# A change to a kernel

A Trainium2 kernel in raw Bass. Each change is traced through the code before it is run; then its result is given, and at the end why.

## The inputs

From the reference program:

~~~python
kernel_name = 'mk_adj_ffn_d1_adj_r2_8df035'
_drawn_inputs = setup_inputs
def setup_inputs(seed: int=0):
    np.random.seed(seed)
    _w = jnp.asarray
    def _rec_inputs():
        import jax
        import jax.numpy as jnp
        _gk = jax.random.key(seed)
        x = 4.136e-05 + 0.9999 * jax.random.normal(jax.random.fold_in(_gk, 1), (4096, 256), jnp.float32)
        _a = jax.random.bernoulli(jax.random.fold_in(_gk, 2), 0.000488281, (4096, 4096))
        _a = jnp.logical_or(_a, jnp.swapaxes(_a, -1, -2))
        _a = jnp.logical_or(_a, jnp.eye(4096, dtype=bool))
        _af = _a.astype(jnp.float32)
        adj = _af
        return (x, adj)
    x, adj = _rec_inputs()
    def _L0_gnn_setup():
        import jax, jax.numpy as jnp
        import numpy as np
        N = 8192
        D_IN = 256
        D_OUT = 256
        AVG_DEG = 32.0
        key = jax.random.key(seed)
        k1, k2, k3, k4 = jax.random.split(key, 4)
        p = AVG_DEG / N
        adjacency = (jax.random.uniform(k1, (N, N)) < p).astype(jnp.float32)
        adjacency = jnp.maximum(adjacency, adjacency.T)
        node_degree = jnp.sum(adjacency, axis=1, keepdims=True) + 1.0
        x = jax.random.normal(k2, (N, D_IN), dtype=jnp.float32)
        W = jax.random.normal(k3, (D_IN, D_OUT), dtype=jnp.float32) * (1.0 / np.sqrt(D_IN))
        b = jax.random.normal(k4, (D_OUT,), dtype=jnp.float32) * 0.01
        return {'x': x, 'adjacency': adjacency, 'node_degree': node_degree, 'W': W, 'b': b}
    _L0_gnn_all = _L0_gnn_setup()
    _L0_gnn_in = {k: v for k, v in _L0_gnn_all.items() if k in ('W', 'b')}
    del _L0_gnn_all
    def _L0_ffn_setup():
        import jax, jax.numpy as jnp
        import numpy as np
        IN_DIM = 256
        HID = 512
        E = 16
        TOPK = 2
        key = jax.random.key(seed)
        ks = jax.random.split(key, 8)
        s = 0.02
        x = jax.random.normal(ks[0], (4, 1024, IN_DIM), dtype=jnp.float32)
        Wr = jax.random.normal(ks[1], (IN_DIM, E), dtype=jnp.float32) * s
        br = jnp.zeros((E,), dtype=jnp.float32)
        W1 = jax.random.normal(ks[2], (E, IN_DIM, HID), dtype=jnp.float32) * s
        b1 = jnp.zeros((E, HID), dtype=jnp.float32)
        W2 = jax.random.normal(ks[3], (E, HID, IN_DIM), dtype=jnp.float32) * s
        b2 = jnp.zeros((E, IN_DIM), dtype=jnp.float32)
        return {'x': x, 'Wr': Wr, 'br': br, 'W1': W1, 'b1': b1, 'W2': W2, 'b2': b2}
    _L0_ffn_all = _L0_ffn_setup()
    _L0_ffn_in = {k: v for k, v in _L0_ffn_all.items() if k in ('Wr', 'br', 'W1', 'b1', 'W2', 'b2')}
    del _L0_ffn_all
    return {'x': x, 'adj': adj, 'L0_gnn_W': _L0_gnn_in['W'], 'L0_gnn_b': _L0_gnn_in['b'], 'L0_ffn_Wr': _L0_ffn_in['Wr'], 'L0_ffn_br': _L0_ffn_in['br'], 'L0_ffn_W1': _L0_ffn_in['W1'], 'L0_ffn_b1': _L0_ffn_in['b1'], 'L0_ffn_W2': _L0_ffn_in['W2'], 'L0_ffn_b2': _L0_ffn_in['b2']}
def setup_inputs(seed=0):
    import zlib
    import numpy as np
    out = dict(_drawn_inputs(seed))
    spreads = {'L0_ffn_br': (0.0, 0.287), 'L0_ffn_b1': (0.0, 0.8), 'L0_ffn_b2': (0.0, 0.272)}
    factors = {'L0_gnn_b': 8.0}
    for name, (base, spread) in spreads.items():
        noise = np.random.default_rng([zlib.crc32(name.encode()), seed]).standard_normal(out[name].shape)
        drawn = base * np.exp(spread * noise) if base else spread * noise
        out[name] = jnp.asarray(drawn.astype(out[name].dtype))
    for name, factor in factors.items():
        out[name] = (out[name] * factor).astype(out[name].dtype)
    return out
~~~

## The kernel

This version passes the check below. Parts that the changes do not touch are left out, as marked.

~~~python
from contextlib import ExitStack
import numpy as np
import concourse.bass as bass
from concourse import mybir
ALU = mybir.AluOpType
ACT = mybir.ActivationFunctionType
AX_X = mybir.AxisListType.X
F32 = mybir.dt.float32
F16 = mybir.dt.float16
I32 = mybir.dt.int32
U32 = mybir.dt.uint32
P = 128
N = 4096
D = 256
E = 16
H = 512
TOPK = 2
T = N // P
DC = D // P
HC = H // P
CH = 4
CW = N // CH
JC = CW // P
# ... lines 24 to 30 stand in the diff
TURN = 2
Q = 4
PQ = P // Q
RUN = 4
WE = 2 * (DC * H + HC * D)
EARLY = E // 2
G = 2 * CH
GRAPH = 4
XC = CH
XT = T // XC
HW = D + 2
EPS = 1e-5
CAP = N
# ... lines 44 to 47 left out
ROOM = CAP + P
PLACES = E * ROOM + P
RW = 272
SX = 2.0 ** 11
SY = 2.0 ** 9
SW = 2.0 ** 8
SH = 2.0 ** 6
def build(nc, x, adj, gnn_W, gnn_b, Wr, br, W1, b1, W2, b2, out):
    ctx = ExitStack()
    def sb(name, shape, dt):
        return ctx.enter_context(nc.sbuf_tensor(name, shape, dt))
    def sem(name):
        return ctx.enter_context(nc.semaphore(name))
# ... lines 61 to 68 stand in the diff
        return e * WE + (2 * which + part) * DC * H
    abuf = sb("abuf", [P, AB * Q * CW], F16)
    arrived = abuf[:, :].rearrange("p (k a w) -> p k a w", k=AB, a=Q)
    b1all = abuf[:, :].bitcast(F32)
    hgs = sb("hgs", [P, 2, H], F32)
    at_xg = sb("at_xg", [P, 2 * U * RW], F16)
    at = at_xg[:, 0:CH * CW].rearrange("p (c w) -> p c w", c=CH)
    wst = sb("wst", [P, 2, DC * H], F32)
    hg = [hgs[:, k, :] for k in range(2)]
    feat = sb("feat", [P, 2, TOPK, RW], F32)
    xgT = feat[:, :, 0, 0:D].bitcast(F16)
    xseT = sb("xseT", [P, 2, D], F32)
    qs = xseT[:, 0, :]
    hh = xseT[:, :, :].bitcast(F16)
    hl = sb("hl", [P, 2, DC * D], F16)
    xg = [at_xg[:, k * 2 * RW:(k + 1) * 2 * RW].bitcast(F32) for k in range(U)]
    xg16 = [g[:, 0:D].bitcast(F16) for g in xg]
# ... lines 86 to 89 left out
    wg_arrival = orows[:, 4:6, :]
    gb = orows[:, 2, :]
    gbm = sb("gbm", [P, D], F16)
    gb_ones = sb("gb_ones", [P, P], F16)
    wr = sb("wr", [P, DC, E], F32)
    brb = sb("brb", [P, E], F32)
    b2s = orows[0:E, 6, :]
    b2l = orows[0:E, 3, :].bitcast(F16)[:, 0:D]
    b2hl = sb("b2hl", [P, D], F16)
    sel = sb("sel", [P, E], F16)
    id32 = sb("id32", [P, P], F32)
    id16 = sb("id16", [P, P], F16)
    before = sb("before", [P, P], F16)
    rest = sb("rest", [P, P], F16)
    ones16 = sb("ones16", [P, P], F16)
    iota_e = sb("iota_e", [P, E], F32)
    iota_p = sb("iota_p", [P, 1], F32)
    first_block = sb("first_block", [P, E], F32)
# ... lines 108 to 120 stand in the diff
    parts = [feat[:, k, :, 0:D].bitcast(F16).rearrange("p k (v d) -> p v k d", v=2) for k in range(2)]
    rowinfo = feat[:, :, :, D:D + 2]
    pad_at = sb("pad_at", [1, E], I32)
    warm = sb("warm", [P, 1], F32)
    base = [orows[:, 7 - k, :] for k in range(2)]
    deg = sb("deg", [P, 2], F32)
    bst = sb("bst", [P, 6], F32)
    mv = sb("mv", [P, 2], F32)
    vr = sb("vr", [P, 2], F32)
    bs = sb("bs", [P, 2], F32)
    lg = sb("lg", [P, E], F32)
    ex2 = sb("ex2", [P, 1], F32)
    p8 = sb("p8", [P, 8], F32)
    i8 = sb("i8", [P, 8], U32)
    sc = sb("sc", [P, 8], F32)
    i2 = sb("i2", [P, 2], F32)
    oh = sb("oh", [P, 2, 2, E], F32)
    msk = sb("msk", [P, 2, E], F16)
    run = sb("run", [P, E], F32)
    firsts = sb("firsts", [P, E], F16)
    junk = sb("junk", [P, 2, E], F32)
    posf = sb("posf", [P, 2], F32)
    posi = sb("posi", [P, 2, 2], I32)
    ids = sb("ids", [P, T], I32)
    cnt = sb("cnt", [P, E], F32)
    nblk = sb("nblk", [P, E], F32)
    cum = sb("cum", [P, E], F32)
    tbl = sb("tbl", [P, 8], F32)
# ... lines 149 to 155 stand in the diff
    ps_X = banks[1]
# ... lines 157 to 163 stand in the diff
    q_o = banks[6:8]
    S = {}
    def ev(name):
        if name not in S:
            S[name] = sem(name)
        return S[name]
    def after(eng, name, t):
        eng.wait_ge(ev(name), t + 1)
    def passed(eng):
        eng.sem_inc(ev("passed"), 1)
    CONSTANTS = 14
    base_out = [sem(f"base_out{k}") for k in range(2)]
    x_in = [sem(f"x_in{c}") for c in range(XC)]
# ... lines 177 to 188 left out
    x_v = x.rearrange("(b n q h) d -> b q n (h d)", b=Q, q=PQ, h=2)
    adj_v = adj.rearrange("(a n i h) (b c) -> n h b i a c", a=Q, i=PQ, h=2, b=Q)
    out_v = out.rearrange("(a n i h) d -> n h a i d", a=Q, i=PQ, h=2)
    def load_adj(eng, i, k, b):
        eng.dma_start(arrived[b * PQ:(b + 1) * PQ, k % AB, :, :],
                      adj_v[bass.ds(pair(i, k), 1), k % 2, b, :, :, :].rearrange("n i a c -> i (n a) c"))\
           .then_inc(a_in[k % AB], 16)
    def load_x(eng, c, b):
        eng.dma_start(xin[b * PQ:(b + 1) * PQ, c * XT:(c + 1) * XT, :].rearrange("p (n h) d -> p n (h d)", h=2),
                      x_v[b][:, c * XT // 2:(c + 1) * XT // 2, :]).then_inc(x_in[c], 16)
# ... lines 199 to 231 left out
    def staged(slot, which):
        return wst[:, slot, :].rearrange("p (c n) -> p c n", c=(DC, HC)[which])
# ... lines 234 to 240 left out
        return isinstance(q, int) and q == 0
    def is_block(at, q, r):
        return isinstance(at[0], int) and at == (q, r)
    def in_table(q, r):
        return blk(q, r) - U
    def write_pads(eng, which):
        eng.wait_ge(ev("counted_out"), 1)
        for e in range(*PADS[which]):
            at_place = eng.value_load(pad_at[0:1, e:e + 1], min_val=e * ROOM, max_val=e * ROOM + CAP)
            eng.dma_start(rows[bass.ds(at_place, P), :], pad[:, :]).then_inc(padded[which], 16)
    def after_pads(eng, which):
        first, end = PADS[which]
        eng.wait_ge(padded[which], 16 * (end - first))
# ... lines 254 to 262 stand in the diff
            sp.dma_start(dst, src).then_inc(ev("consts_in"), 16)
        for c in (2, 3):
            for b in QUEUE[0] + QUEUE[1]:
                load_x(sp, c, b)
        def store_base(i, k):
            after(sp, "base_made", tile(i, k))
            sp.dma_start(out_v[bass.ds(pair(i, k), 1), k % 2, :, :, :].rearrange("n a i d -> (n a) i d"), base[k % 2])\
              .then_inc(base_out[k % 2], 16)
        def load_b1():
            sp.wait_ge(ev("at_made"), T * CH)
            b1_v = b1.rearrange("(c e) h -> c (e h)", c=CH).unsqueeze(1)
            n = E * H // CH
            for c in range(CH):
                sp.dma_start(b1all[:, c * n:(c + 1) * n], b1_v[c].broadcast_to([P, n])).then_inc(ev("b1_in"), 16)
        def step(i, k):
# ... lines 278 to 282 left out
            if isinstance(t, int) and t == 0:
                sp.wait_ge(ev("b2_cut"), 1)
                after(sp, "b2_zeros", 0)
                sp.dma_start(b2hl[E:2 * E, :], b2l).then_inc(ev("b2_in"), 16)
            if k % 2 == 0 and is_(t, lambda t: t < T):
                which = k // 2
                if is_(i, lambda i: i >= 1):
                    sp.wait_ge(ev("w_cut"), i * 2 + which - 1)
                sp.dma_start(staged(which, which), w_dram(i, which)).then_inc(w_in[which], 16)
        over_tiles(sp, step)
        def load_block(q, r):
            if not isinstance(q, int) or q > 0:
                after_added(sp, q - 1, r)
            if fixed(q):
                row = r * ROOM
            else:
                passed(sp)
                row = sp.value_load(tab[0:1, bass.ds(in_table(q, r), 1)], min_val=0, max_val=PLACES - P)
            sp.dma_start(xg[r], rows[bass.ds(row, P), :]).then_inc(xg_in[r], 16)
        def load_late(j):
            sp.wait_ge(ev("w_cut"), 2 * EARLY + (j - 1 if j >= 2 else 0))
            sp.dma_start(staged(j % 2, j % 2), w_dram(EARLY + j // 2, j % 2)).then_inc(w_late[j % 2], 16)
        AHEAD = 4
        def bstep(q, r):
# ... lines 307 to 309 left out
            if is_block(nxt, 0, PADS[1][0]):
                after_pads(sp, 1)
            if is_block(nxt, 1, 0):
                after(sp, "table_made", 0)
                sp.wait_ge(ev("spare_pads"), 16)
                after_pads(sp, 2)
# ... lines 316 to 319 left out
        write_pads(sp, 0)
        for odd in (0, 1):
            sp.wait_ge(listed[odd], 16 * TOPK * T // 2)
        sp.wait_ge(ev("multiplied"), T * CH)
        after_pads(sp, 0)
        for r in range(AHEAD):
            load_block(0, r)
        over_blocks(sp, bstep)
        for b in (BLOCKS - 2, BLOCKS - 1):
            after_added(sp, *divmod(b, U))
    @block.tensor
    def _(pe):
# ... lines 332 to 338 left out
        def xf_T(s, odd):
# ... lines 340 to 342 left out
            for c in range(DC):
                mm = pe.transpose(ps_X[:, c * P:(c + 1) * P], xf[:, odd, c * P:(c + 1) * P], id32[:, :])
            mm.then_inc(ev("xf_T"), 1)
        def logits(r):
# ... lines 347 to 349 left out
            for c in range(DC):
                mm = pe.matmul(ps_S[:, 0:E], xfT[:, c * P:(c + 1) * P], wr[:, c, :], start=c == 0, stop=c == DC - 1)
            mm.then_inc(ev("logits"), 1)
        def rank(v, odd):
            after(pe, "mask_made", v)
            pe.matmul(ps_P[:, 0:E], before[:, :], msk[:, odd, :], start=False, stop=True, skip_group_check=True)\
              .then_inc(ev("ranked"), 1)
        def count(v, odd):
            after(pe, "place_read", v)
            pe.matmul(ps_P[:, 0:E], rest[:, :], msk[:, odd, :], start=False, stop=True, skip_group_check=True)\
              .then_inc(ev("counted"), 1)
        def own_parts(t):
            return [part.rearrange("p n d -> p (n d)")
                    for part in (yh[:, bass.ds(t, 1), 0:D], yl[:, bass.ds(t, 1), :])]
        def own_rows(t, odd):
            for part in own_parts(t):
                pe.matmul(ps_acc[odd][:, 0:D], id16[:, :], part, start=False, stop=False)
        def neighbours(odd, j):
            c = j // JC
            w = at[:, c, :].rearrange("p (n i h) -> p n h i", n=JC // 2, h=2)[:, j % JC // 2, j % 2, :]
            both = [lambda: pe.matmul(ps_acc[odd][:, 0:D + 1], w, yh[:, j, 0:D + 1],
                                      start=j == 0, stop=j == T - 1),
                    lambda: pe.matmul(ps_acc[odd][:, 0:D], w, yl[:, j, :], start=False, stop=False)]
            if j == T - 1:
                both.reverse()
            for product in both:
# ... lines 376 to 403 stand in the diff
                    after(pe, "y_low", j)
                    neighbours(0, j)
                    if j == JC:
                        own_rows(0, 0)
                        after(pe, "gb_cut", 0)
                        after(pe, "gb_ones", 0)
                        own_product(0)
        def step(i, k):
            t, odd = tile(i, k), k % 2
            s, r = t - 1, t - 2
            has_t = is_(t, lambda t: 1 <= t < T)
            has_s = is_(s, lambda s: 0 <= s < T)
            has_r = is_(r, lambda r: 0 <= r < T)
            for g in range(G):
# ... lines 418 to 421 left out
                        after(pe, "pooled", t - 2)
                if has_t:
                    for j in range(g * JC // 2, (g + 1) * JC // 2):
                        neighbours(odd, j)
                if g == 0 and has_t:
                    own_rows(t, odd)
                    own_product(t)
                if g == 4 and has_r:
                    rank(r, odd)
                if g == 5 and has_s:
                    xf_T(s, 1 - odd)
                if g == 6 and has_r:
# ... lines 434 to 442 stand in the diff
            landed(pe, xg_in, q, r)
            for c in range(2 * DC):
                mm = pe.transpose(q_x[r % 2][:, c * P:(c + 1) * P], xg16[r][:, c * P:(c + 1) * P], id16[:, :])
            mm.then_inc(ev("tokens_T"), 1)
        expert = {}
        def expert_of(q, r):
            if fixed(q):
                return r
            return pe.value_load(tab[0:1, bass.ds(in_table(q, r) + P, 1)], min_val=0, max_val=E - 1)
        def hidden(q, r):
            e = expert[r] = expert_of(q, r)
            pe.wait_ge(ev("w_cut"), e * 2 + 2)
            after(pe, "tokens_T_copied", blk(q, r))
            n = 0
            for c in range(DC):
                high = xgT[:, r % 2, c * P:(c + 1) * P]
                low = xgT[:, r % 2, D + c * P:D + (c + 1) * P]
                wh = wall[:, bass.ds(w_at(e, 0, 0) + c * H, H)]
                wl = wall[:, bass.ds(w_at(e, 0, 1) + c * H, H)]
                for a, w in ((high, wh), (high, wl), (low, wh)):
                    mm = pe.matmul(q_h[r % 2][:, :], a, w, start=n == 0, stop=n == 3 * DC - 1)
                    n += 1
            mm.then_inc(ev("hidden"), 1)
        def hidden_T(q, r):
            after(pe, "gelued", blk(q, r))
            for c in range(HC):
                mm = pe.transpose(q_g[r % 2][:, c * P:(c + 1) * P], hg[r % 2][:, c * P:(c + 1) * P], id32[:, :])
            mm.then_inc(ev("hidden_T"), 1)
        def expert_out(q, r):
# ... lines 472 to 477 left out
            for c in range(HC):
                high, low = hh[:, r % 2, c * P:(c + 1) * P], hl[:, r % 2, c * P:(c + 1) * P]
                wh = wall[:, bass.ds(w_at(e, 1, 0) + c * D, D)]
                wl = wall[:, bass.ds(w_at(e, 1, 1) + c * D, D)]
                for a, w in ((high, wh), (high, wl), (low, wh)):
                    mm = pe.matmul(q_o[r % 2][:, 0:D], a, w, start=False, stop=n == 3 * HC - 1)
                    n += 1
            mm.then_inc(ev("expert_out"), 1)
        pe.wait_ge(ev("table_step"), 14)
        for k, c in enumerate((3, 4)):
            mm = pe.matmul(ps_R[0:1, k * P:(k + 1) * P], tbl[:, c:c + 1], id32[:, :], start=True, stop=True)
        mm.then_inc(ev("table_T"), 1)
        after(pe, "earlier_ready", 0)
        pe.matmul(ps_S[0:1, 0:P], tbl[:, 5:6], id32[:, :], start=True, stop=True).then_inc(ev("earlier_T"), 1)
# ... lines 492 to 508 left out
    def _(act):
        def cut_high_weights(i, which):
            act.wait_ge(w_in[which], i * 16 + 16)
            n = DC * H
            act.activation(wall[:, bass.ds(w_at(i, which, 0), n)], wst[:, which, :], ACT.Copy, scale=SW)\
               .then_inc(ev("w_high"), 1)
        def copy_xf_T(r):
# ... lines 516 to 518 left out
            act.activation(xfT, ps_X[:, 0:D], ACT.Copy).then_inc(ev("xf_T_copied"), 1)
        def copy_own(t):
# ... lines 521 to 523 left out
            act.activation(qs, ps_Z[:, 0:D], ACT.Copy, scale=1.0 / SY).then_inc(ev("own_copied"), 1)
        def high_part(i, k):
# ... lines 526 to 529 left out
            act.activation(parts[k % 2][:, 0, :, :], xf_twice[k % 2], ACT.Copy)\
               .then_inc(ev("high_made"), 1)
        def place_numbers(i, k):
# ... lines 533 to 535 left out
                act.wait_ge(listed[k % 2], pair(i, k) * 16 * TOPK)
            act.activation(posi[:, k % 2, :], posf[:, :], ACT.Copy).then_inc(ev("placed"), 1)
        def make_base(i, k):
            r = tile(i, k)
            if is_(r, lambda r: r >= 2):
                act.wait_ge(base_out[k % 2], pair(i, k) * 16)
            if isinstance(r, int) and r < 2:
                act.wait_ge(ev("b2_in"), 16)
            after(act, "base_scale", r)
            after(act, "base_shift", r)
            act.activation(base[k % 2], x1, ACT.Identity, scale=bs[:, 0:1], bias=bs[:, 1:2]).then_inc(ev("base_made"), 1)
        def exps(v):
            after(act, "top_l", v)
# ... lines 549 to 580 stand in the diff
        act.activation(b2hl[0:E, :], b2s, ACT.Copy, scale=SW).then_inc(ev("b2_high"), 1)
        def step(i, k):
            t = tile(i, k)
            s, r = t - 1, t - 2
            has_s = is_(s, lambda s: 0 <= s < T)
            has_r = is_(r, lambda r: 0 <= r < T)
            if has_r:
                high_part(i, k - 2)
                exps(r)
            if is_(t, lambda t: t < T):
                copy_own(t)
            if has_s:
                make_base(i, k - 1)
# ... lines 594 to 600 left out
        act.activation(warm[:, :], mhalf[:, 0:1], ACT.Gelu).then_inc(ev("gelu_warm"), 1)
# ... lines 602 to 605 left out
        def cut_high_late(j):
            act.wait_ge(w_late[j % 2], j // 2 * 16 + 16)
            n = DC * H
            a = w_at(EARLY + j // 2, j % 2, 0)
            act.activation(wall[:, a:a + n], wst[:, j % 2, :], ACT.Copy, scale=SW).then_inc(ev("w_high"), 1)
# ... lines 611 to 613 left out
        def cut_high(q, r):
            after(act, "hidden_T", blk(q, r))
            if not isinstance(q, int) or blk(q, r) >= 2:
                after(act, "expert_out", blk(q, r) - 2)
            act.activation(hh[:, r % 2, :], q_g[r % 2][:, :], ACT.Copy, scale=SH).then_inc(ev("high_cut"), 1)
        def bstep(q, r):
            prev = shift(q, r, -1)
            if exists(q, r):
                gelu(q, r)
            if exists(*prev):
                cut_high(*prev)
            if late(q, r) is not None:
                cut_high_late(late(q, r))
        over_blocks(act, bstep)
# ... lines 628 to 657 stand in the diff
        def transpose_chunk(i, k, c):
            n = tile(i, k) * CH + c
            V.wait_ge(a_in[k % AB], (tile(i, k) - k % AB) * (16 * Q // AB) + 16 * Q)
            if is_(n, lambda n: n >= CH):
                V.wait_ge(ev("multiplied"), n - CH + 1)
            V.transpose(at[:, c, :].bitcast(I32).rearrange("p (n a i) -> p a n i", a=Q, i=PQ),
                        arrived[:, k % AB, :, c * CW // CH:(c + 1) * CW // CH].bitcast(I32)
                        .rearrange("p a (n q) -> p a n q", q=PQ))\
# ... lines 666 to 689 stand in the diff
        after(V, "b2_high", 0)
        V.scalar_tensor_tensor(out=b2l, in0=b2s, scalar=SW, in1=b2hl[0:E, :],
                               op0=ALU.mult, op1=ALU.subtract).then_inc(ev("b2_cut"), 1)
        def degree(s, odd):
            V.wait_ge(ev("multiplied"), s * CH + CH)
            V.tensor_scalar(deg[:, 0:1], ps_acc[odd][:, D:D + 1], 1.0, SY, ALU.max, ALU.mult).then_inc(ev("degree"), 1)
        def one_over_degree(s):
            after(V, "degree", s)
            V.reciprocal(deg[:, 1:2], deg[:, 0:1]).then_inc(ev("dinv"), 1)
        def pool_y(s, odd):
            after(V, "own_copied", s)
            after(V, "dinv", s)
            V.scalar_tensor_tensor(out=pooled[:, :], in0=ps_acc[odd][:, 0:D], scalar=deg[:, 1:2], in1=qs,
                                   op0=ALU.mult, op1=ALU.add).then_inc(ev("pooled"), 1)
        def residual(s):
# ... lines 705 to 707 left out
            V.scalar_tensor_tensor(out=x1, in0=pooled[:, :], scalar=0.0,
                                   in1=xin[:, bass.ds(s, 1), :].rearrange("p n d -> p (n d)"),
                                   op0=ALU.max, op1=ALU.add).then_inc(ev("x1_made"), 1)
        def x1_stats(s):
            after(V, "x1_made", s)
            V.bn_stats(bst[:, :], x1).then_inc(ev("x1_stats"), 1)
# ... lines 714 to 717 left out
        def x1_var(s):
            after(V, "x1_aggr", s)
            V.tensor_scalar(vr[:, 0:1], mv[:, 1:2], EPS, SX ** -2, ALU.add, ALU.mult).then_inc(ev("x1_var"), 1)
        def cut_low_weights(i, which):
            after(V, "w_high", i * 2 + which)
            n = DC * H
            V.scalar_tensor_tensor(out=wall[:, bass.ds(w_at(i, which, 1), n)], in0=wst[:, which, :], scalar=SW,
                                   in1=wall[:, bass.ds(w_at(i, which, 0), n)],
                                   op0=ALU.mult, op1=ALU.subtract).then_inc(ev("w_cut"), 1)
        def norm_x1(s, odd):
# ... lines 728 to 733 left out
            V.tensor_scalar(bs[:, 0:1], vr[:, 1:2], 1.0 / SX, 1.0, ALU.mult, ALU.add).then_inc(ev("base_scale"), 1)
            V.tensor_scalar(bs[:, 1:2], mv[:, 0:1], vr[:, 1:2], -1.0 / SX, ALU.mult, ALU.mult).then_inc(ev("base_shift"), 1)
            V.tensor_scalar(xf[:, odd, :], x1, mv[:, 0:1], vr[:, 1:2], ALU.subtract, ALU.mult)\
             .then_inc(ev("xf_made"), 1)
        def add_router_bias(r):
            after(V, "logits", r)
            V.scalar_tensor_tensor(out=lg[:, :], in0=ps_S[:, 0:E], scalar=1.0 / SX, in1=brb[:, :],
                                   op0=ALU.mult, op1=ALU.add).then_inc(ev("lg_made"), 1)
# ... lines 742 to 758 left out
        def mask(r, odd):
# ... lines 760 to 762 left out
            V.tensor_tensor(msk[:, odd, :], oh[:, odd, 0, :], oh[:, odd, 1, :], ALU.add).then_inc(ev("mask_made"), 1)
        def put_places(i, j):
            v, odd = tile(i, j), j % 2
            after(V, "ranked", v)
            V.tensor_tensor(junk[:, :, :], oh[:, odd, :, :], ps_P[:, 0:E].unsqueeze(1).broadcast_to([P, 2, E]), ALU.mult)\
             .then_inc(ev("place_read"), 1)
            after(V, "exps_made", v)
            V.tensor_scalar(sc[:, 0:1], ex2[:, :], 1.0, 1e-9, ALU.add, ALU.max).then_inc(ev("top_sum"), 1)
# ... lines 771 to 775 left out
            V.tensor_reduce(posf[:, :], junk[:, :, :], AX_X, ALU.add).then_inc(ev("place_sum"), 1)
# ... lines 777 to 781 left out
            V.tensor_scalar(rowinfo[:, odd, 0, 1:2], sc[:, 1:2], 1.0 / (SH * SW), None, ALU.mult)\
             .then_inc(ev("weight0_put"), 1)
            V.tensor_scalar(rowinfo[:, odd, 1, 1:2], ex2[:, :], sc[:, 1:2], 1.0 / (SH * SW), ALU.mult, ALU.mult)\
             .then_inc(ev("weight_put"), 1)
        V.wait_ge(ev("constants"), CONSTANTS)
        V.wait_ge(ev("consts_in"), 16 * len(consts))
        V.tensor_scalar(odd_p[:, :], iota_p[:, :], 0.5, -0.25, ALU.mult, ALU.add).then_inc(ev("odd_step"), 1)
        after(V, "odd_step", 0)
        V.tensor_scalar(odd_p[:, :], odd_p[:, :], 2.0 ** 23, None, ALU.add).then_inc(ev("odd_step"), 1)
        after(V, "odd_step", 1)
        V.tensor_scalar(odd_p[:, :], odd_p[:, :], 2.0 ** 23, -2.0, ALU.subtract, ALU.mult).then_inc(ev("odd_step"), 1)
        after(V, "odd_step", 2)
        V.tensor_scalar(odd_p[:, :], odd_p[:, :], iota_p[:, 0:1], None, ALU.add).then_inc(ev("odd_step"), 1)
# ... lines 795 to 841 left out
        V.tensor_copy(pad_at[:, :], ps_P[0:1, 0:E]).then_inc(ev("counted_out"), 1)
        V.tensor_copy(run[:, :], ps_P[:, 0:E]).then_inc(ev("run_copied"), 1)
        after(V, "run_copied", 0)
        V.tensor_scalar(cnt[:, :], run[:, :], P / 2 - 0.5, 1.0 / P, ALU.add, ALU.mult).then_inc(ev("table_step"), 1)
        V.wait_ge(ev("table_step"), 1)
        V.tensor_scalar(cnt[:, :], cnt[:, :], 2.0 ** 23, None, ALU.add).then_inc(ev("table_step"), 1)
        V.wait_ge(ev("table_step"), 2)
        V.scalar_tensor_tensor(out=nblk[:, :], in0=cnt[:, :], scalar=2.0 ** 23, in1=first_block[:, :],
                               op0=ALU.subtract, op1=ALU.subtract).then_inc(ev("table_step"), 1)
# ... lines 851 to 856 left out
        V.tensor_tensor(tmp3, tri, nblk[:, :].unsqueeze(1).broadcast_to([P, E, E]), ALU.mult)\
         .then_inc(ev("table_step"), 1)
        V.wait_ge(ev("table_step"), 5)
        V.tensor_reduce(cum[:, :], tmp3, AX_X, ALU.add).then_inc(ev("table_step"), 1)
# ... lines 861 to 863 left out
        V.tensor_reduce(tbl[:, 0:1], cum[:, :], AX_X, ALU.add).then_inc(ev("table_step"), 1)
        V.tensor_tensor_reduce(out=junk[:, 0, :], in0=cum[:, :], in1=nblk[:, :], scale=1.0, scalar=0.0,
                               op0=ALU.mult, op1=ALU.add, accum_out=tbl[:, 1:2]).then_inc(ev("table_step"), 1)
        V.wait_ge(ev("table_step"), 9)
        V.tensor_scalar(tbl[:, 4:5], tbl[:, 0:1], float(E - 1), None, ALU.min).then_inc(ev("table_step"), 1)
        V.tensor_scalar(tbl[:, 6:7], tbl[:, 0:1], float(EARLY), float(P), ALU.is_lt, ALU.mult)\
         .then_inc(ev("table_step"), 1)
        V.tensor_scalar(tbl[:, 2:3], iota_p[:, 0:1], tbl[:, 1:2], float(P), ALU.subtract, ALU.mult)\
         .then_inc(ev("table_step"), 1)
        V.wait_ge(ev("table_step"), 12)
        V.scalar_tensor_tensor(out=tbl[:, 3:4], in0=tbl[:, 0:1], scalar=float(ROOM), in1=tbl[:, 2:3],
                               op0=ALU.mult, op1=ALU.add).then_inc(ev("table_step"), 1)
        V.wait_ge(ev("table_step"), 13)
        V.tensor_scalar(tbl[:, 3:4], tbl[:, 3:4], tbl[:, 6:7], float(E * ROOM), ALU.add, ALU.min)\
# ... lines 878 to 880 left out
        V.tensor_scalar(tbl[:, 5:6], tbl[:, 1:2], odd_p[:, 0:1], 0.5, ALU.add, ALU.mult)\
         .then_inc(ev("earlier_step"), 1)
        after(V, "earlier_step", 0)
        V.tensor_scalar(tbl[:, 5:6], tbl[:, 5:6], -0.25, 2.0 ** 23, ALU.add, ALU.add).then_inc(ev("earlier_step"), 1)
        after(V, "earlier_step", 1)
        V.tensor_scalar(tbl[:, 5:6], tbl[:, 5:6], 2.0 ** 23, 16.0, ALU.subtract, ALU.mult)\
         .then_inc(ev("earlier_step"), 1)
        after(V, "earlier_step", 2)
        V.tensor_scalar(tbl[:, 5:6], tbl[:, 5:6], 16.0 * U / 2, None, ALU.add).then_inc(ev("earlier_ready"), 1)
# ... lines 890 to 907 left out
        def bias1(q, r, e):
# ... lines 909 to 911 left out
            V.scalar_tensor_tensor(out=hg[r % 2], in0=q_h[r % 2][:, :], scalar=1.0 / (SX * SW),
                                   in1=b1all[:, bass.ds(e * H, H)],
                                   op0=ALU.mult, op1=ALU.add).then_inc(ev("biased"), 1)
        def cut_low(q, r):
            after(V, "high_cut", blk(q, r))
            V.scalar_tensor_tensor(out=hl[:, r % 2, :], in0=q_g[r % 2][:, :], scalar=SH, in1=hh[:, r % 2, :],
                                   op0=ALU.mult, op1=ALU.subtract).then_inc(ev("low_cut"), 1)
        def weigh(q, r):
# ... lines 920 to 922 left out
            V.tensor_scalar(orow[r], q_o[r % 2][:, 0:D], info[r][:, 1:2].bitcast(F32), None, ALU.mult)\
             .then_inc(ev("weighted"), 1)
        def cut_low_late(j):
            after(V, "w_high", 2 * EARLY + j)
            n = DC * H
            a, b = w_at(EARLY + j // 2, j % 2, 0), w_at(EARLY + j // 2, j % 2, 1)
            V.scalar_tensor_tensor(out=wall[:, b:b + n], in0=wst[:, j % 2, :], scalar=SW, in1=wall[:, a:a + n],
                                   op0=ALU.mult, op1=ALU.subtract).then_inc(ev("w_cut"), 1)
# ... lines 931 to 934 left out
                e = expert_of(q, r)
            if exists(*nxt):
                copy_tokens_T(*nxt)
            if exists(q, r):
                bias1(q, r, e)
            if exists(*prev):
                cut_low(*prev)
            if exists(*prev2):
                weigh(*prev2)
            if late(q, r) is not None:
                cut_low_late(late(q, r))
        over_blocks(V, bstep)
# ... lines 947 to 959 stand in the diff
        L.affine_select(out=before[:, :], in_=ones16[:, :], compare_op=ALU.is_gt, fill=0.0, base=0,
                        pattern=[[1, P]], channel_multiplier=-1).then_inc(ev("constants"), 1)
        L.iota(iota_e[:, :], [[1, E]], base=0, channel_multiplier=0, allow_small_or_imprecise_dtypes=True)\
         .then_inc(ev("constants"), 1)
# ... lines 964 to 973 stand in the diff
         .then_inc(ev("p_run"), 1)
        after(L, "p_run", 0)
        L.affine_select(out=run[:, :], in_=run[:, :], compare_op=ALU.is_ge, fill=0.0, base=0,
                        pattern=[[0, E]], channel_multiplier=-1).then_inc(ev("p_run"), 1)
        after(L, "p_run", 1)
        L.tensor_copy(firsts[:, :], run[:, :]).then_inc(ev("constants"), 1)
        for half in (0, 1):
# ... lines 981 to 987 stand in the diff
        L.iota(pad[:, D:D + 1].bitcast(I32), [[0, 1]], base=N, channel_multiplier=1).then_inc(ev("pad_made"), 1)
        L.memset(sel[:, :], 0.0).then_inc(ev("sel_made"), 1)
        for k in range(2):
# ... lines 991 to 1011 stand in the diff
        L.memset(tri, 1.0).then_inc(ev("tri_ones"), 1)
        after(L, "tri_ones", 0)
        L.affine_select(out=tri, in_=tri, compare_op=ALU.is_ge, fill=0.0, base=0,
                        pattern=[[1, E], [-1, E]], channel_multiplier=0).then_inc(ev("tri_made"), 1)
        def more_adj(i, k):
            t = tile(i, k)
            if is_(t, lambda t: t >= AB):
                L.wait_ge(ev("at_made"), t * CH - (AB - 1) * CH)
            for b in range(Q):
                load_adj(L, i, k, b)
        def rstd1(s):
            after(L, "x1_var", s)
            L.tensor_tensor(vr[:, 1:2], vr[:, 0:1], mhalf[:, 0:1], ALU.pow).then_inc(ev("x1_rstd"), 1)
        def low_part(s, odd):
            after(L, "high_made", s)
            L.tensor_tensor(parts[odd][:, 1, :, :], xf_twice[odd], parts[odd][:, 0, :, :], ALU.subtract)\
# ... lines 1028 to 1052 left out
        def add_results(q, r):
# ... lines 1054 to 1063 left out
            L.indirect_dma_start(out, bass.IndirectOffsetOnAxis(ap=info[r][:, 0:1].bitcast(U32), axis=0),
                                 orow[r], None, bounds_check=N - 1, oob_is_err=False, compute_op=ALU.add)\
# ... lines 1066 to 1076 left out
def kernel(**inputs):
# ... lines 1078 to 1087 left out
    for i, (shape, dtype) in enumerate(_OUTS):
# ... lines 1089 to 1092 left out
    got = tuple(r.results[0][f"out_{i}_dram"] for i in range(len(_OUTS)))
    return got[0]
~~~

## The check

Each version is built for the chip and then run in the instruction-level simulator with its race detector on. The run must end, and the outputs must be finite and agree with the reference within bounds. A version can fail by a data race, a semaphore race, a deadlock, NaN or inf, wrong values, a read of memory that it has not written, or a refusal by the build. The simulator fills memory that was never written with NaN and refuses most reads of bytes that still belong to an earlier tile. The race detector takes semaphore waits and drains, with what follows from them, as order. Queue order serves between TensorE's matmuls and transposes, except in the row-tile case below; on another engine it does not order a compute instruction's write after an earlier compute instruction's read, whatever the distance. It also counts as data races, when nothing orders them, two engines on one PSUM bank and 32-partition quadrant, reads included; two matmuls from different row tiles of one tiling mode into one bank and quadrant; and two Pool instructions in which different Q7 cores both read or both write the same 16 partitions, the cores being counted from each operand's start partition. A wait on an engine's compute instruction covers its earlier compute instructions. Most reads of SBUF or PSUM bytes last written under another tensor's name are refused, padding included.

## Change 1, to the kernel above

~~~diff
--- before.py
+++ after.py
@@ -24,7 +24,8 @@
 AB = 4
 DEPTH = 2
 LAG = 6
-XR = 4
+GROUPS = ((0, 2), (2, 5), (5, 8)) + tuple((n, n + 4) for n in range(8, 32, 4))
+LEAD = 5
 SG = 2.0 ** 8
 QUEUE = ((0, 1), (2, 3))
 PADS = ((0, 4), (4, 8), (8, 16))
@@ -61,8 +62,8 @@
     rows = nc.dram_tensor("rows", (PLACES, RW), F32, kind="Internal").ap()
     wall = sb("wall", [P, EARLY * WE + 2 * T * D + T * (HW + D)], F16)
     xin = wall[:, EARLY * WE:EARLY * WE + 2 * T * D].bitcast(F32).rearrange("p (n d) -> p n d", d=D)
-    xn = wall[:, 0:2 * XR * D].bitcast(F32).rearrange("p (n d) -> p n d", d=D)
-    xnT = wall[:, 2 * XR * D:2 * (XR + 2) * D].bitcast(F32).rearrange("p (n d) -> p n d", d=D)
+    xT = wall[:, 0:4 * D].bitcast(F32).rearrange("p (n d) -> p n d", d=D)
+    one_dth = wall[:, 4 * D:4 * D + 2 * P].bitcast(F32)
     yparts = wall[:, EARLY * WE + 2 * T * D:].rearrange("p (n w) -> p n w", w=HW + D)
     yh, yl = yparts[:, :, 0:HW], yparts[:, :, HW:HW + D]
     def w_at(e, which, part):
@@ -108,13 +109,10 @@
     mhalf = sb("mhalf", [P, XT], F32)
     xf = sb("xf", [P, 2, D], F32)
     xf_twice = [xf[:, k, :].unsqueeze(1).broadcast_to([P, TOPK, D]) for k in range(2)]
-    mean = sb("mean", [P, T], F32)
     rstd = sb("rstd", [P, T], F32)
-    st6 = sb("st6", [P, XC, XT, 6], F32)
-    var8 = sb("var8", [P, XC, XT], F32)
-    dif8 = sb("dif8", [P, XT], F32)
-    minus = sb("minus", [P, T], F32)
-    shift0 = sb("shift0", [P, T], F32)
+    st6 = sb("st6", [P, T, 6], F32)
+    var = sb("var", [P, T], F32)
+    dif = sb("dif", [P, T], F32)
     pooled = sb("pooled", [P, D], F32)
     x1 = orows[:, 0, :]
     xfT = orows[:, 1, :]
@@ -149,7 +147,7 @@
     tab = pooled[0:1, :].bitcast(I32)
     earlier = xf[0:1, 0, 0:P].bitcast(I32)
     odd_p = sb("odd_p", [P, 1], F32)
-    tri = st6.rearrange("p c k s -> p (c k s)").bitcast(F16)[:, 0:E * E].rearrange("p (e f) -> p e f", f=E)
+    tri = st6.rearrange("p n s -> p (n s)").bitcast(F16)[:, 0:E * E].rearrange("p (e f) -> p e f", f=E)
     tmp3 = orows[:, 0, :].rearrange("p (e f) -> p e f", f=E)
     banks = [ctx.enter_context(nc.psum_tensor(f"bank{i}", [P, 512], F32)) for i in range(8)]
     ps_P = banks[0]
@@ -157,7 +155,8 @@
     ps_acc = banks[2:4]
     ps_Z, ps_S, ps_R = banks[5:8]
     ps_xT = (banks[4], banks[1])
-    ps_Y = (banks[6], banks[7])
+    ps_Y = (banks[6], banks[7], banks[3])
+    ps_mean = banks[5]
     q_x = [b[:, :].bitcast(F16) for b in banks[0:2]]
     q_h = banks[2:4]
     q_g = banks[4:6]
@@ -254,9 +253,9 @@
     block = ctx.enter_context(nc.Block())
     @block.sync
     def _(sp):
+        sp.dma_start(wg_arrival, gnn_W.rearrange("(c p) n -> p c n", p=P)).then_inc(ev("w_gnn_in"), 16)
         for b in QUEUE[0]:
             load_x(sp, 0, b)
-        sp.dma_start(wg_arrival, gnn_W.rearrange("(c p) n -> p c n", p=P)).then_inc(ev("w_gnn_in"), 16)
         for b in QUEUE[0]:
             load_x(sp, 1, b)
         for dst, src in consts:
@@ -376,28 +375,40 @@
                 mm = product()
             if (j + 1) % JC == 0:
                 mm.then_inc(ev("multiplied"), 1)
+        def column_means():
+            pe.wait_ge(ev("w_gnn_in"), 16)
+            after(pe, "one_dth", 0)
+            for c in range(DC):
+                mm = pe.matmul(ps_mean[:, 0:D], one_dth, wg_arrival[:, c, :], start=c == 0, stop=c == DC - 1)
+            mm.then_inc(ev("w_means"), 1)
         def x_T(n):
-            after(pe, "x_normed", n)
+            if n % XT == 0:
+                pe.wait_ge(x_in[n // XT], 16 * Q)
             if n >= 2:
                 after(pe, "x_T_copied", n - 2)
             for c in range(DC):
-                mm = pe.transpose(ps_xT[n % 2][:, c * P:(c + 1) * P], xn[:, n % XR, c * P:(c + 1) * P], id32[:, :])
+                mm = pe.transpose(ps_xT[n % 2][:, c * P:(c + 1) * P], xin[:, n, c * P:(c + 1) * P], id32[:, :])
             mm.then_inc(ev("x_T"), 1)
         def x_times_W(n):
             after(pe, "x_T_copied", n)
-            if n >= 2:
-                after(pe, "y_low", n - 2)
+            if n >= 3:
+                after(pe, "y_low", n - 3)
             for c in range(DC):
-                mm = pe.matmul(ps_Y[n % 2][:, 0:D], xnT[:, n % 2, c * P:(c + 1) * P], wg_arrival[:, c, :],
+                mm = pe.matmul(ps_Y[n % 3][:, 0:D], xT[:, n % 2, c * P:(c + 1) * P], wg_arrival[:, c, :],
                                start=c == 0, stop=c == DC - 1)
             mm.then_inc(ev("y_made"), 1)
         def first_tile():
             for n in range(T + LAG):
                 if n < T:
                     x_T(n)
+                if n == 1:
+                    after(pe, "w_centred", 0)
                 if 0 <= n - 1 < T:
                     x_times_W(n - 1)
                 j = n - LAG
+                if j == 0:
+                    pe.wait_ge(ev("constants"), CONSTANTS)
+                    pe.matmul(ps_P[:, 0:E], ones16[:, :], firsts[:, :], start=True, stop=True)
                 if j >= 0:
                     if j % JC == 0:
                         pe.wait_ge(ev("at_made"), j // JC + 1)
@@ -434,9 +445,8 @@
                     count(r, odd)
                 if g == 7 and has_s:
                     logits(s)
-        pe.wait_ge(ev("constants"), CONSTANTS)
-        pe.wait_ge(ev("w_gnn_in"), 16)
-        pe.matmul(ps_P[:, 0:E], ones16[:, :], firsts[:, :], start=True, stop=True)
+        column_means()
+        pe.wait_ge(ev("p_id32"), 2)
         first_tile()
         over_tiles(pe, step)
         def tokens_T(q, r):
@@ -549,32 +559,26 @@
             if is_(v, lambda v: v >= 1):
                 after(act, "weight_put", v - 1)
             act.activation(ex2[:, :], p8[:, 0:1], ACT.Exp, scale=-1.0, bias=p8[:, 1:2]).then_inc(ev("exps_made"), 1)
-        def normalize(n):
-            if n % XT == 0:
-                after(act, "x_shift", n // XT)
-            if n >= XR:
-                after(act, "x_T", n - XR)
-            act.activation(xn[:, n % XR, :], xin[:, n, :], ACT.Identity, scale=rstd[:, n:n + 1], bias=shift0[:, n:n + 1])\
-               .then_inc(ev("x_normed"), 1)
         def copy_x_T(n):
             after(act, "x_T", n)
             if n >= 2:
                 after(act, "y_made", n - 2)
-            act.activation(xnT[:, n % 2, :], ps_xT[n % 2][:, 0:D], ACT.Copy).then_inc(ev("x_T_copied"), 1)
+            act.activation(xT[:, n % 2, :], ps_xT[n % 2][:, 0:D], ACT.Copy).then_inc(ev("x_T_copied"), 1)
         def high_y(n):
+            for g, (first, _) in enumerate(GROUPS):
+                if n == first:
+                    after(act, "rstd_made", g)
             after(act, "y_made", n)
-            act.activation(yh[:, n, 0:D], ps_Y[n % 2][:, 0:D], ACT.Copy, scale=SY).then_inc(ev("y_high"), 1)
+            act.activation(yh[:, n, 0:D], ps_Y[n % 3][:, 0:D], ACT.Identity, scale=rstd[:, n:n + 1]).then_inc(ev("y_high"), 1)
         for c in (0, 1):
             for b in QUEUE[1]:
                 load_x(act, c, b)
-        for n in range(T + 2):
+        for n in range(T + 1):
             if n < T:
-                normalize(n)
+                copy_x_T(n)
             if 0 <= n - 1 < T:
-                copy_x_T(n - 1)
-            if 0 <= n - 2 < T:
-                high_y(n - 2)
-            if n == 2:
+                high_y(n - 1)
+            if n == T // 4:
                 act.wait_ge(ev("consts_in"), 16 * len(consts))
                 act.activation(gbm[:, :], gb, ACT.Copy, scale=SG).then_inc(ev("gb_high"), 1)
         after(act, "b2_zeros", 0)
@@ -628,30 +632,30 @@
     @block.vector
     def _(dve):
         V = dve
-        def stats_of(c, k):
-            if k == 0:
-                V.wait_ge(x_in[c], 16 * Q)
-            V.bn_stats(st6[:, c, k, :], xin[:, c * XT + k, :]).then_inc(ev("bn"), 1)
-        def stats(c):
-            after(V, "bn", c * XT + XT - 1)
-            m_e, m_o = st6[:, c, :, 1], st6[:, c, :, 4]
-            v_e, v_o = st6[:, c, :, 2], st6[:, c, :, 5]
-            V.tensor_tensor(mean[:, c * XT:(c + 1) * XT], m_e, m_o, ALU.add).then_inc(ev("mean_sum"), 1)
-            V.tensor_tensor(dif8[:, :], m_e, m_o, ALU.subtract).then_inc(ev("dif"), 1)
-            V.tensor_tensor(var8[:, c, :], v_e, v_o, ALU.add).then_inc(ev("var_sum"), 1)
-            after(V, "mean_sum", c)
-            V.tensor_scalar(minus[:, c * XT:(c + 1) * XT], mean[:, c * XT:(c + 1) * XT], -0.5, None, ALU.mult)\
-             .then_inc(ev("minus_made"), 1)
-            after(V, "minus_made", c)
-            after(V, "dif", c)
-            V.tensor_tensor(dif8[:, :], dif8[:, :], dif8[:, :], ALU.mult).then_inc(ev("dif2"), 1)
-            after(V, "dif2", c)
-            after(V, "var_sum", c)
-            V.scalar_tensor_tensor(out=var8[:, c, :], in0=dif8[:, :], scalar=D / 4.0, in1=var8[:, c, :],
-                                   op0=ALU.mult, op1=ALU.add).then_inc(ev("var_made"), 1)
-            after(V, "var_made", c)
-            V.tensor_scalar(var8[:, c, :], var8[:, c, :], 1.0 / D, EPS, ALU.mult, ALU.add)\
-             .then_inc(ev("var_ready"), 1)
+        def centre_W():
+            after(V, "w_means", 0)
+            for c in range(DC):
+                mm = V.tensor_tensor(wg_arrival[:, c, :], wg_arrival[:, c, :], ps_mean[:, 0:D], ALU.subtract)
+            mm.then_inc(ev("w_centred"), 1)
+        def stats_of(n):
+            if n % XT == 0:
+                V.wait_ge(x_in[n // XT], 16 * Q)
+            V.bn_stats(st6[:, n, :], xin[:, n, :]).then_inc(ev("bn"), 1)
+        def variance(g):
+            first, end = GROUPS[g]
+            cols = slice(first, end)
+            after(V, "bn", end - 1)
+            V.tensor_tensor(dif[:, cols], st6[:, cols, 1], st6[:, cols, 4], ALU.subtract).then_inc(ev("dif"), 1)
+            V.tensor_tensor(var[:, cols], st6[:, cols, 2], st6[:, cols, 5], ALU.add).then_inc(ev("var_sum"), 1)
+            after(V, "dif", g)
+            V.tensor_tensor(dif[:, cols], dif[:, cols], dif[:, cols], ALU.mult).then_inc(ev("dif2"), 1)
+            after(V, "var_sum", g)
+            V.tensor_scalar(var[:, cols], var[:, cols], 1.0 / D, EPS, ALU.mult, ALU.add).then_inc(ev("var_eps"), 1)
+            after(V, "dif2", g)
+            after(V, "var_eps", g)
+            V.scalar_tensor_tensor(out=var[:, cols], in0=dif[:, cols], scalar=0.25, in1=var[:, cols],
+                                   op0=ALU.mult, op1=ALU.add).then_inc(ev("var_ready"), 1)
+        V.memset(one_dth, 1.0 / D).then_inc(ev("one_dth"), 1)
         V.memset(b2hl[:, :], 0.0).then_inc(ev("b2_zeros"), 1)
         V.memset(gb_ones[:, :], SY / SG / (P // 2)).then_inc(ev("gb_ones"), 1)
         V.memset(yh[:, :, D:D + 2], 1.0).then_inc(ev("ones_made"), 1)
@@ -666,24 +670,23 @@
              .then_inc(ev("at_made"), 1)
         def low_y(n):
             after(V, "y_high", n)
-            V.scalar_tensor_tensor(out=yl[:, n, :], in0=ps_Y[n % 2][:, 0:D], scalar=SY, in1=yh[:, n, 0:D],
+            V.scalar_tensor_tensor(out=yl[:, n, :], in0=ps_Y[n % 3][:, 0:D], scalar=rstd[:, n:n + 1], in1=yh[:, n, 0:D],
                                    op0=ALU.mult, op1=ALU.subtract).then_inc(ev("y_low"), 1)
-        for k in range(XT):
-            stats_of(0, k)
-        stats(0)
-        for c in range(XC):
-            if c > 0:
-                transpose_chunk(0, 0, c)
-            for k in range(XT):
-                if c + 1 < XC and k < XT // 2:
-                    stats_of(c + 1, 2 * k)
-                    stats_of(c + 1, 2 * k + 1)
-                if c + 1 < XC and k == XT // 2:
-                    stats(c + 1)
-                low_y(c * XT + k)
-                if c == 0 and k == 3:
-                    transpose_chunk(0, 0, 0)
-            if c == 0:
+        def stats_up_to(n):
+            stats_of(n)
+            for g, (_, end) in enumerate(GROUPS):
+                if n == end - 1:
+                    variance(g)
+        centre_W()
+        for n in range(LEAD):
+            stats_up_to(n)
+        for n in range(T):
+            low_y(n)
+            if n + LEAD < T:
+                stats_up_to(n + LEAD)
+            if n % XT == XT // 2:
+                transpose_chunk(0, 0, n // XT)
+            if n == T // 4 + 2:
                 after(V, "gb_high", 0)
                 V.scalar_tensor_tensor(out=gbm[P // 2:P, :], in0=gb[P // 2:P, :], scalar=SG, in1=gbm[P // 2:P, :],
                                        op0=ALU.mult, op1=ALU.subtract).then_inc(ev("gb_cut"), 1)
@@ -947,13 +950,14 @@
     @block.gpsimd
     def _(pool):
         L = pool
-        for b in range(Q):
-            load_adj(L, 0, 0, b)
-        L.memset(ones16[:, :], 1.0).then_inc(ev("p_ones16"), 1)
         L.memset(id32[:, :], 0.0).then_inc(ev("p_id32"), 1)
         L.wait_ge(ev("p_id32"), 1)
         L.affine_select(out=id32[:, :], in_=id32[:, :], compare_op=ALU.not_equal, fill=1.0, base=0,
                         pattern=[[-1, P]], channel_multiplier=1).then_inc(ev("p_id32"), 1)
+        L.memset(mhalf[:, :], -0.5).then_inc(ev("constants"), 1)
+        for b in range(Q):
+            load_adj(L, 0, 0, b)
+        L.memset(ones16[:, :], 1.0).then_inc(ev("p_ones16"), 1)
         L.wait_ge(ev("p_id32"), 2)
         L.tensor_copy(id16[:, :], id32[:, :]).then_inc(ev("constants"), 1)
         L.wait_ge(ev("p_ones16"), 1)
@@ -964,10 +968,10 @@
         L.iota(iota_p[:, :], [[0, 1]], base=0, channel_multiplier=1, allow_small_or_imprecise_dtypes=True)\
          .then_inc(ev("constants"), 1)
         for a in range(Q):
-            L.wait_ge(ev("constants"), 4 + a)
+            L.wait_ge(ev("constants"), 5 + a)
             L.iota(ids[a * PQ:(a + 1) * PQ, :], [[2 * PQ, T // 2], [1, 2]], base=a * CW, channel_multiplier=2)\
              .then_inc(ev("constants"), 1)
-        L.wait_ge(ev("constants"), 4 + Q)
+        L.wait_ge(ev("constants"), 5 + Q)
         L.affine_select(out=rest[:, :], in_=ones16[:, :], compare_op=ALU.is_ge, fill=0.0, base=0,
                         pattern=[[-1, P]], channel_multiplier=1).then_inc(ev("constants"), 1)
         L.iota(run[:, :], [[ROOM, E]], base=0, channel_multiplier=0, allow_small_or_imprecise_dtypes=True)\
@@ -981,7 +985,6 @@
             L.iota(first_block[:, half * EARLY:E - EARLY + half * EARLY], [[ROOM // P, EARLY]],
                    base=half * EARLY * ROOM // P + 1 - half, channel_multiplier=0,
                    allow_small_or_imprecise_dtypes=True).then_inc(ev("constants"), 1)
-        L.memset(mhalf[:, :], -0.5).then_inc(ev("constants"), 1)
         L.memset(pad[:, :], 0.0).then_inc(ev("pad_zero"), 1)
         L.memset(feat[:, :, :, D:RW], 0.0).then_inc(ev("constants"), 1)
         after(L, "pad_zero", 0)
@@ -991,21 +994,17 @@
             L.wait_ge(ev("sel_made"), 1 + k)
             L.affine_select(out=sel[:, :], in_=sel[:, :], compare_op=ALU.not_equal, fill=SH, base=-E * k,
                             pattern=[[-1, E]], channel_multiplier=1).then_inc(ev("sel_made"), 1)
-        def rstd0(c):
-            after(L, "var_ready", c)
-            cols = slice(c * XT, (c + 1) * XT)
-            L.tensor_tensor(rstd[:, cols], var8[:, c, :], mhalf[:, :], ALU.pow).then_inc(ev("rstd_made"), 1)
-            after(L, "rstd_made", c)
-            after(L, "minus_made", c)
-            L.tensor_tensor(shift0[:, cols], minus[:, cols], rstd[:, cols], ALU.mult).then_inc(ev("x_shift"), 1)
-        rstd0(0)
-        for b in range(Q):
-            load_adj(L, 0, 1, b)
-        rstd0(1)
-        for b in range(Q):
-            load_adj(L, 0, 2, b)
-        rstd0(2)
-        rstd0(3)
+        def rstd0(g):
+            cols = slice(*GROUPS[g])
+            after(L, "var_ready", g)
+            L.tensor_tensor(rstd[:, cols], var[:, cols], mhalf[:, 0:cols.stop - cols.start], ALU.pow).then_inc(ev("rstd_raw"), 1)
+            after(L, "rstd_raw", g)
+            L.tensor_scalar(rstd[:, cols], rstd[:, cols], SY, None, ALU.mult).then_inc(ev("rstd_made"), 1)
+        for g in range(len(GROUPS)):
+            rstd0(g)
+            if g in (3, 5, 7):
+                for b in range(Q):
+                    load_adj(L, 0, (g - 1) // 2, b)
         after(L, "pad_made", 0)
         L.dma_start(rows[E * ROOM:PLACES, :], pad[:, :]).then_inc(ev("spare_pads"), 16)
         L.wait_ge(ev("constants"), CONSTANTS)
~~~

### Trace

1. Inventory, in diff order.
- Constants: `XR` goes; `GROUPS` gives (0,2),(2,5),(5,8),(8,12)...(28,32), nine groups; `LEAD = 5`.
- `wall`: `xT` takes fp16 columns 0..1023 and `one_dth` 1024..1279.
- Statistics: `st6` [P,32,6], `var`, `dif`; `mean`, `minus`, `shift0` go. `tri` is re-viewed.
- PSUM: `ps_Y` becomes banks 6, 7, 3; `ps_mean` is bank 5.
- SP: the W load goes first.
- PE: `column_means`, raw-x transposes, y slots mod 3, the `ps_P` matmul moves to j == 0.
- ACT: `normalize` goes; `high_y` scales by `rstd`.
- DVE: `centre_W`, `variance(g)`, a new prologue loop.
- Pool: `id32` and `mhalf` first, `constants` thresholds plus one, `rstd0(g)`, adjacency prologue loads at g in (3, 5, 7).

2. Algebra. `column_means` gives sum over k of W[k,n]/D, the same on all 128 output partitions. Subtracting it from both W chunks gives x @ W' = (x - mean) @ W. For the variance, M2 = M2e + M2o + dif²·D/4; divided by D this is (M2e+M2o)/D + 0.25·dif², exactly the code. EPS is added once. `rstd` is then multiplied by SY, so `yh` and `yl` keep their scale.

3. `wall` reuse. Do expert 0's weights overwrite `xT` or `one_dth` early? The high part for `w_at(0,0,0)` is 0..1023, written by ACT after its `high_y(31)` waited for `y_made` 32, hence after PE's last read of `xT`. The low part begins at 1024; DVE had waited for `w_means`, which covers both `one_dth` reads. Closed.

4. Bank 5. PE writes `ps_mean`, DVE reads it after `w_means`, and PE waits `after(pe, "w_centred", 0)` at n = 1 before any `x_times_W`; `own_product(0)` comes at j = 8. `x_times_W` reads W only after centring. DVE sees the W load through PE's `w_gnn_in` wait and then `w_means`.

5. Bank 3. `ps_Y[2]` is also `ps_acc[1]`. In `first_tile` only `ps_acc[0]`, bank 2, accumulates. Its last user as y is n = 29; PE waits `y_low` through 31 before tile 1 starts. For slot reuse, n = 3 waits `y_low` 0, n = 31 waits `y_low` 28. Ordered.

6. ACT and `xT`. `copy_x_T(n)` waits `x_T` n and `y_made` n-2, matching two slots. `x_T(n)` waits `x_T_copied` n-2, matching banks 4 and 1. `high_y` waits `rstd_made` at the first n of each group; `low_y` inherits that through `y_high`. Identity takes a [P,1] scale with the default bias, and the default bias already serves `ACT.Gelu` in the warm-up.

7. DVE hazards. In `variance`, `dif2` waits `dif` g, the scaling waits `var_sum` g, and the final op waits `dif2` and `var_eps`. `bn` reaches `end` before the group starts. `stats_of(8)` waits `x_in[1]` at 64. No unguarded read remains.

8. Progress. Stats 0..4 make groups 0 and 1 available before `low_y(0)`. `low_y(n)` brings stats n+5, so group 2 (end 8) is ready after `low_y(2)`, group 3 after `low_y(6)`, and group 8 after `low_y(26)`, before n = 28. Chunk transposes come at n = 4, 12, 20, 28; PE asks for them at its n = 6, 14, 22, 30, while `low_y(28)` needs only PE's n = 29. `gb_high` follows `high_y(7)`, `gb_cut` is at n = 10, and PE needs it at n = 14. No cycle.

9. Pool constants. The order is `mhalf` 1, `id16` 2, `before` 3, `iota_e` 4, `iota_p` 5; waits `5 + a` and `5 + Q` fit. The total stays 14. `mhalf` is covered before `rstd0(0)`. PE waits `p_id32` 2 before transposes and `constants` before `ones16` and `firsts`. `tri` uses 256 of 384 fp16 columns of `st6`, after all `var_ready` waits.

10. Adjacency loads. Before, the Pool prologue loaded tile 0, then `load_adj(L, 0, 1, b)` and `load_adj(L, 0, 2, b)`: tiles 0, 1, 2. Now `(g - 1) // 2` is 1 at g = 3, 2 at g = 5, and 3 at g = 7. A third load is new: tile 3 into `arrived` slot 3, on `a_in[3]`. Did unchanged code already load tile 3?

11. The steady step of Pool is left out (1028 to 1052). Yet tile 3 is a required adjacency tile, no removed line loads it, and the earlier version passes, so retained code must load it. The printed helper agrees: `more_adj` has `if is_(t, lambda t: t >= AB)`, a test with a use only when it is also called for t < 4, and prologue tiles 0..2 leave exactly t = 3. The diff alters neither the helper nor its calls, so tile 3 is loaded twice.

12. Consequence. For t = 3 `more_adj` takes no `at_made` wait. Neither printed path waits for `a_in[3]` between the loads. Both write the same four partition bands of `arrived[:, 3, :, :]`. The Trainium skill's DMA page, in "Two DMAs through the same engine are not ordered", says that only the completion semaphore orders dependent DMAs, so a shared Pool queue does not order these writes. That is write against write.

13. The semaphore suffers too. Slot 3 now receives 128 from tile 3, while DVE waits `(3 - 3) * 16 + 64` = 64 there. Increments of either load can satisfy it, and DVE can transpose while the other still writes. Tile 7's wait for 128 can pass before its load lands. Identical source bytes make the first duplication harmless in value, but not unordered access. The steady loads run ahead of DVE's transpose of tile 3, so the overlapping DMA writes are met before the ambiguous wait.

14. Weighing. The arithmetic, bank reuse and progress close. The duplicate tile-3 load rests on a deduction about retained code, with strong support from the passing version. A data race on `arrived` slot 3 is expected first; an ambiguous `a_in[3]` wait is the nearest alternative label.

Verdict before the run: it fails with a data race (chance of passing: 13 in 100).

### Result

The version failed with a data race.

~~~text
RaceCondition: Single-core race (core 0)
WRITE(abuf) without proper synchronization with prior op WRITE(abuf) that updates a_in3 to 16, but this WRITE only waited on a_in3 >= 0. Both are SDMA packets (numbered per (queue, engine) ring, over the whole run, in the order their producers registered them): prior is packets on SWDGE queue 0 (qPoolDynamic) engines 0,1,2,3,4,5,6,7,8,9,10,11,12,13,14,15 (#12 on engine 0); current is packets on SWDGE queue 0 (qPoolDynamic) engines 0,1,2,3,4,5,6,7,8,9,10,11,12,13,14,15 (#17 on engine 0): same ring (engine 0), but no packet from #12 up to (not including) #17 carries DMB or WB, and a bit on the l [cut]
Prior Instruction I-11024 :  PL DMACopy out=[dt.float16@abuf_set+12288:[[16384, 32], [1024, 4], [1, 1024]]] in=[dt.float32@in_adj_dram_set+266240:[[8192, 32], [4194304, 4], [1, 1024]]] queue=qPoolDynamic mode=Copy oob_is_err=True cce_op=AluOpType.bypass single_packet=False ant_dge_precooked=False  update:S[a_in3]+=16
Current Instruction I-11038 :  PL DMACopy out=[dt.float16@abuf_set+12288:[[16384, 32], [1024, 4], [1, 1024]]] in=[dt.float32@in_adj_dram_set+266240:[[8192, 32], [4194304, 4], [1, 1024]]] queue=qPoolDynamic mode=Copy oob_is_err=True cce_op=AluOpType.bypass single_packet=False ant_dge_precooked=False  update:S[a_in3]+=16
~~~

## Trying a fix

Steps 10 to 12 found it: both `load_adj` copies fill `abuf_set+12288`, slot 3 band 0, from offset 266240 (tile 3), and the second waits only `a_in3 >= 0`. Slot 3 needs one load; `more_adj` likely supplies it, so the `g == 7` load should go. The message is cut.

~~~diff
--- before.py
+++ after.py
@@ -1003,5 +1003,5 @@
         for g in range(len(GROUPS)):
             rstd0(g)
-            if g in (3, 5, 7):
+            if g in (3, 5):
                 for b in range(Q):
                     load_adj(L, 0, (g - 1) // 2, b)
~~~

The prologue again issues tiles 0, 1 and 2, as before the change, so `a_in[3]` gains 64 per tile and DVE's wait for 64 names a single load. The patch adds no space or semaphore. If the left-out Pool steps did not load tile 3, DVE would deadlock, but the earlier version passed with that division. The remaining risk is a second fault hidden in the new statistics or bank 3 use; steps 3 to 9 hold on recount. Chance of passing: 88 in 100.

The patched version passed the check.

The pass confirms that a single load of tile 3 removes the reported write pair; the patched version was not run on a chip. The patch cures the fault and adds no wait. It gives up the prologue's early issue of tile 3. That `more_adj` issues the remaining load was a guess at left-out lines, marked as likely. The run bears out that a load remains, but does not name the caller.

## Why change 1 failed

The rule is in the message and in step 12's page of the Trainium skill: a DMA that reads or writes bytes that an earlier DMA writes is ordered after it by a wait for that DMA's completion, not by a shared engine or queue. Before the change no such wait was needed for the first loads, because slots 0 to 3 each took one first load.

A chip could be harmed too, though not by the reported pair itself, which writes equal bytes. DVE can transpose stale bytes before tile 7 lands. Not run.

The trace in hindsight. The forecast was right. Steps 10 and 11 decided it: the fourth prologue tile against the tile that retained code already loads. Recounted: nine groups, slot 3 at 12288, waits of 64 and 128, the last y use of bank 3 at n = 29, `constants` total 14. Step 11 rested on left-out Pool lines and inferred the second load; the two identical DMAs in the message settle that it exists. Step 13's claim that the steady loads run ahead of DVE also rested on unseen lines; the report of the write pair first agrees with it. The patched version has neither the write pair nor step 13's surplus on `a_in[3]`.

To carry over. When prologue loads move into a loop with computed indices, list the tiles they now load against the removed ones and against the first tile of the steady loop. A slot loaded twice also puts its cumulative semaphore one load ahead of every later wait.
